# A change to a kernel

A Trainium2 kernel in raw Bass. Each change is traced through the code before it is run; then its result is given, and at the end why.

## The inputs

From the reference program:

~~~python
kernel_name = 'mk_decoder_preln_d1_seqx_r8_2d640b'
~~~

The reference program's inputs, by name, type and shape:

~~~text
x: float32 [8, 128, 512]
ctx_4096: float32 [8, 128, 512]
L0_attn_w_q: float32 [512, 4096]
L0_attn_w_k: float32 [512, 1024]
L0_attn_w_v: float32 [512, 1024]
L0_attn_w_o: float32 [4096, 512]
L0_ffn_gate_qweight: int32 [64, 1376]
L0_ffn_gate_scales: float16 [4, 1376]
L0_ffn_gate_zeros: int32 [4, 172]
L0_ffn_up_qweight: int32 [64, 1376]
L0_ffn_up_scales: float16 [4, 1376]
L0_ffn_up_zeros: int32 [4, 172]
L0_ffn_down_qweight: int32 [172, 512]
L0_ffn_down_scales: float16 [11, 512]
L0_ffn_down_zeros: int32 [11, 64]
~~~

## The kernel

This version passes the check below. Parts that the changes do not touch are left out, as marked.

~~~python
from contextlib import ExitStack
import concourse.bass as bass
from concourse import mybir
ALU = mybir.AluOpType
ACT = mybir.ActivationFunctionType
AX_X = mybir.AxisListType.X
F32 = mybir.dt.float32
F32R = mybir.dt.float32r
F16 = mybir.dt.float16
I32 = mybir.dt.int32
P = 128
EPS = 1e-5
MASKED = -1e30
NIBBLES = 8
PRIME = 2
def decoder_kernel(nc, x, ctx_in, w_q, w_k, w_v, w_o,
                   gate_q, gate_s, gate_z, up_q, up_s, up_z, down_q, down_s, down_z, out):
    NB, S, H = x.shape
    T = NB * S
    HC = H // P
    NG = w_k.shape[1] // P
    HG = w_q.shape[1] // w_k.shape[1]
    HALF = 512
    NH = T // HALF
    BH = HALF // S
    INTER = gate_q.shape[1]
    NT = (INTER + P - 1) // P
    SCALE = float(P) ** -0.5
    assert S == P and H == HALF and NH == 2 and HG == 4 and NG % 2 == 0
    HBLK = ["k", "v"] + [f"q{j}" for j in range(HG)]
    BLOCKS = [(u, 1) for u in HBLK] + [(u, 0) for u in HBLK]
# ... lines 32 to 41 stand in the diff
    with ExitStack() as stack:
        def sem(name):
            return stack.enter_context(nc.semaphore(name))
        def allocator(scope):
            return lambda name, shape, dt=F32: scope.enter_context(nc.sbuf_tensor(name, shape, dt))
        sb = allocator(stack)
        xacc = sb("xacc", [P, NB, H])
        xn = sb("xn", [P, 2, H])
# ... lines 50 to 62 left out
        f_w = sb("f_w", [P, 2, HC, P])
# ... lines 64 to 68 left out
        rowinv = sb("rowinv", [P, 2, HG])
# ... lines 70 to 72 left out
        xinv = sb("xinv", [P, 2])
        part_i = sb("part_i", [P, 1], I32)
        q_shift = sb("q_shift", [P, 1], I32)
        z_shift = sb("z_shift", [P, NIBBLES], I32)
# ... lines 77 to 82 stand in the diff
            xt_lo = sb("xt_lo", [P, HC, T], F32R)
            wq_hi = sb("wq_hi", [P, HG, HC, P], F32R)
            wq_lo = sb("wq_lo", [P, HG, HC, P], F32R)
# ... lines 86 to 93 left out
            wo_hi = sb("wo_hi", [P, HG, H], F32R)
            wo_lo = sb("wo_lo", [P, HG, H], F32R)
            qt = sb("qt", [P, HG, T])
            kt = sb("kt", [P, T])
            vt = sb("vt", [P, HALF])
            v_hi = sb("v_hi", [P, NB, P], F32R)
            v_lo = sb("v_lo", [P, NB, P], F32R)
            probs = sb("probs", [P, 2, HG, P])
            pt_hi = sb("pt_hi", [P, HG, P], F32R)
# ... lines 103 to 125 stand in the diff
        consts_pool = sem("consts_pool")
        consts_dve = sem("consts_dve")
# ... lines 128 to 134 left out
        ln_lo = [sem(f"ln_lo{i}") for i in range(3)]
        w_hi = sem("w_hi")
        w_lo = sem("w_lo")
        proj_done = sem("proj_done")
        proj_out = sem("proj_out")
        vt_done = sem("vt_done")
        vt_hi = sem("vt_hi")
        vt_lo = sem("vt_lo")
# ... lines 143 to 152 left out
        pv_done = sem("pv_done")
        athi_ready = sem("athi_ready")
# ... lines 155 to 160 stand in the diff
        xs_exp = sem("xs_exp")
        xs_inv = sem("xs_inv")
# ... lines 163 to 168 left out
        fw_ready = sem("fw_ready")
        fhi_ready = sem("fhi_ready")
        flo_ready = sem("flo_ready")
        gu_done = sem("gu_done")
        sig_ready = sem("sig_ready")
        gs_ready = sem("gs_ready")
        int_ready = sem("int_ready")
# ... lines 176 to 182 left out
        CTX_BLOCKS = NG * NBLK
        LAST = NG - 1
        ATT = NG * NB
        TILES = NB
        def weight(unit, raw=False):
# ... lines 188 to 193 left out
        def width(n):
            return min(P, INTER - n * P)
        block = stack.enter_context(nc.Block())
        @block.sync
        def _(sp):
# ... lines 199 to 223 left out
            def load_down(c):
# ... lines 225 to 228 left out
                sp.dma_start(f_s[0:w, r, 0].rearrange("p a b -> p (a b)"),
                             down_s[c:c + 1, :].to_broadcast([w, H])).then_inc(ld_f[r], 16)
                sp.dma_start(f_z[0:w, r, 0].rearrange("p a b -> p (a b)"),
                             down_z[c:c + 1, :].to_broadcast([w, H // NIBBLES])).then_inc(ld_f[r], 16)
            for b in range(NB):
                sp.dma_start(xacc[:, b, :], x[b]).then_inc(ld_x[b], 16)
                if b == BH - 1:
                    load_w("k", 0)
                    load_w("v", 0)
                    load_w("q", 0)
# ... lines 239 to 244 stand in the diff
                    sp.wait_ge(w_lo, before + 1)
                    load_w("k", g + 1)
                    sp.wait_ge(w_lo, before + 2)
                    load_w("v", g + 1)
                    sp.wait_ge(w_lo, before + 2 + HG)
# ... lines 250 to 257 stand in the diff
                load_ffn(n)
            for c in range(NT):
                done = 2 * (NT - 1) if c == 0 else 2 * NT + c - 1
                sp.wait_ge(fm_ready, done)
                sp.wait_ge(fw_ready, done)
                load_down(c)
            for b in range(NB):
                sp.wait_ge(y_ready, b + 1)
                sp.dma_start(out[b], xacc[:, b, :]).then_inc(stored, 16)
            sp.wait_ge(stored, 16 * NB)
        @block.tensor
        def _(pe):
            for s in (score_done, pt_done, pv_done, o_done, gu_done):
                pe.sem_inc(s, PRIME)
            def passes(dst, a_hi, a_lo, b_hi, b_lo, start, stop):
                pe.matmul(dst, a_hi, b_hi, start=start, stop=False)
                pe.matmul(dst, a_hi, b_lo, start=False, stop=False)
                return pe.matmul(dst, a_lo, b_hi, start=False, stop=stop)
            def turn_tile(bank, src):
                for c in range(HC):
                    mm = pe.transpose(psum[:, bank, c * P:(c + 1) * P], src[:, c * P:(c + 1) * P], ident[:])
                return mm
            def project(unit, n, bank):
                hi, lo = weight(unit)
                cols = slice(n * HALF, (n + 1) * HALF)
                for c in range(HC):
                    mm = passes(psum[:, bank, :], hi[:, c, :], lo[:, c, :], xt_hi[:, c, cols],
                                xt_lo[:, c, cols], c == 0, c == HC - 1)
                mm.then_inc(proj_done, 1)
            def turn_v():
                for k in range(BH):
                    mm = pe.transpose(psum[:, BK_VT, k * P:(k + 1) * P], vt[:, k * P:(k + 1) * P], ident[:])
                mm.then_inc(vt_done, 1)
            pe.wait_ge(consts_pool, 4)
            for b in range(NB):
# ... lines 293 to 296 left out
                if b >= BH:
                    i = b - BH
                    pe.wait_ge(ln_lo[0], max(BH, b - 1))
                    pe.wait_ge(w_lo, i + 1)
                    if i >= 2:
                        pe.wait_ge(proj_out, i - 1)
                    project(HBLK[i], 0, BK_PROJ[i % 2])
            pe.wait_ge(ln_lo[0], NB)
            pe.wait_ge(proj_out, 2)
            turn_v()
            for i in range(NB - BH, FIRST_BLOCKS):
# ... lines 308 to 350 stand in the diff
                for t in range(SLOTS):
                    if t < NB:
                        pe.wait_ge(masked, step + t + PRIME)
                        pe.wait_ge(proj_out, blocks + (0 if t < BH else len(HBLK)))
                        for j in range(HG):
                            mm = pe.matmul(psum[:, BK_S, j * P:(j + 1) * P],
                                           qt[:, j, t * P:(t + 1) * P], kt[:, t * P:(t + 1) * P],
                                           start=True, stop=True)
                        mm.then_inc(score_done, 1)
                    if 1 <= t <= NB:
                        u = t - 1
                        pe.wait_ge(prob_ready, step + u + 1)
                        pe.wait_ge(ptlo_ready, step + u + PRIME)
                        for j in range(HG):
                            mm = pe.transpose(psum[:, BK_T, j * P:(j + 1) * P], probs[:, u % 2, j, :], ident[:])
                        mm.then_inc(pt_done, 1)
                    if t in TURN_V and (more or TURN_V[t] == 1):
                        n = TURN_V[t]
                        i = BLOCKS.index(("v", n))
# ... lines 370 to 375 stand in the diff
                            continue
                        k = HBLK.index(unit)
                        pe.wait_ge(w_lo, g * UNITS + (k + 1 if n == 1 else FIRST_UNITS + HG + k + 1))
# ... lines 379 to 385 stand in the diff
                        pe.wait_ge(vt_lo, g * NH + (1 if u < BH else 2))
                        pe.wait_ge(atlo_ready, step + u + PRIME)
                        passes(psum[:, BK_PV, :], v_hi[:, u, :], v_lo[:, u, :],
# ... lines 389 to 437 stand in the diff
                                f_lo[0:w, r, m].rearrange("p a b -> p (a b)"), c == 0, c == NT - 1)
                    if c == NT - 1:
                        mm.then_inc(down_done, 1)
                if c < NT - 1:
                    mm.then_inc(gu_done, 1)
        @block.scalar
        def _(act):
# ... lines 445 to 450 left out
            def project_out(unit, n, bank):
                cols = slice(n * HALF, (n + 1) * HALF)
# ... lines 453 to 460 left out
            def normalise(b, k, dst):
                act.wait_ge(rstd_ready[k], b + 1)
                if b >= 2:
                    act.wait_ge(ln_turned[k], b - 1)
                act.activation(dst[:, b % 2, :], xacc[:, b, :], ACT.Identity, bias=shift[:, b:b + 1],
                               scale=rstd[:, b:b + 1]).then_inc(ln_ready[k], 1)
            for i in range(NB + 1):
# ... lines 468 to 473 left out
                if i >= BH + 2:
                    j = i - BH - 2
                    act.wait_ge(proj_done, j + 1)
                    project_out(HBLK[j], 0, BK_PROJ[j % 2])
            for i in range(NB - BH - 1, FIRST_BLOCKS):
                if i == 3:
                    act.wait_ge(vt_done, 1)
# ... lines 481 to 495 stand in the diff
                    if b >= 2:
                        act.wait_ge(xc_done, b - 1)
                    act.activation(xprobs[:, b % 2, :], psum[:, BK_XS, 0:P], ACT.Exp,
                                   bias=xneg[:, b % 2:b % 2 + 1], scale=SCALE,
# ... lines 500 to 515 stand in the diff
                    if 1 <= t <= NB:
                        u = t - 1
                        act.wait_ge(pt_done, step + u + 1 + PRIME)
                        act.wait_ge(pv_done, step + u + PRIME)
                        act.copy(pt_hi[:], psum[:, BK_T, :].rearrange("p (a b) -> p a b", a=HG)
                                 ).then_inc(pthi_ready, 1)
                    if t < NB:
                        act.wait_ge(neg_ready, step + t + 1)
# ... lines 524 to 528 left out
                    if t in TURN_V and (more or TURN_V[t] == 1):
                        n = TURN_V[t]
# ... lines 531 to 536 stand in the diff
                            continue
                        act.wait_ge(proj_done, blocks + i + 1)
                        if unit == "v":
                            act.wait_ge(vt_done, g * NH + (2 - n))
                        else:
# ... lines 542 to 548 stand in the diff
                        act.wait_ge(o_done, step + u - 1 + PRIME)
# ... lines 550 to 556 stand in the diff
                                act.wait_ge(ld_w["o"], g * 16 + 16)
                                act.wait_ge(o_done, step + PRIME)
                            split_first(unit)
                        elif more:
                            act.wait_ge(ld_w[unit[0]], g * 16 + 32)
                            act.wait_ge(proj_done, blocks + BLOCKS.index((unit, 1)) + 1)
                            split_first(unit)
            with act.Fori(0, LAST) as g:
# ... lines 565 to 577 stand in the diff
                act.copy(f_hi[:, r, m, :, 0:w], f_w[:, m, :, 0:w]).then_inc(fhi_ready, 1)
            def tile_weights(n, r, w):
                for m in range(2):
                    weight_first(n * 2 + m, r, m, n * 2 + m - 3, w)
            def down_weights(c):
                w, r, m = width(c), (NT + c) % 2, (c // 2) % 2
                act.wait_ge(fw_ready, 2 * NT + c + 1)
                act.wait_ge(gu_done, (2 * (NT - 2 + c % 2) + m + 1 if c < 4 else 2 * NT + c - 3) + PRIME)
                act.copy(f_hi[0:w, r, m], f_w[0:w, c % 2]).then_inc(fhi_ready, 1)
# ... lines 587 to 601 stand in the diff
            for n in range(NT - 3, NT):
                inner(n, n % 2, width(n))
                if n + 1 < NT:
                    tile_weights(n + 1, (n + 1) % 2, width(n + 1))
# ... lines 606 to 616 left out
        def _(pool):
# ... lines 618 to 634 left out
            def inverse_deviation(b, k):
                v, r, n = vareps[:, b:b + 1], rstd[:, b:b + 1], newton[:, b:b + 1]
                pool.wait_ge(var_ready[k], b + 1)
                after(pool.tensor_scalar(v, meanvar[:, b, 1:2], EPS, 1.0, ALU.add, ALU.mult))
                after(pool.tensor_tensor(r, v, halfneg[:], ALU.pow))
                after(pool.tensor_tensor(n, r, r, ALU.mult))
                after(pool.tensor_tensor(n, n, v, ALU.mult))
                after(pool.tensor_scalar(n, n, -0.5, 1.5, ALU.mult, ALU.add))
                after(pool.tensor_tensor(r, r, n, ALU.mult))
                pool.tensor_scalar(shift[:, b:b + 1], meanvar[:, b, 0:1], r, -1.0, ALU.mult,
                                   ALU.mult).then_inc(rstd_ready[k], 1)
# ... lines 646 to 655 left out
            def group(g, more):
                step, n = g * NB, 0
                for t in range(SLOTS):
                    if t < NB:
                        pool.wait_ge(inv_ready, step + t + 1)
                        pool.tensor_tensor(probs[:, t % 2], probs[:, t % 2],
                                           rowinv[:, t % 2, :].unsqueeze(2).to_broadcast([P, HG, P]),
                                           ALU.mult).then_inc(prob_ready, 1)
                    for unit in SPLIT.get(t, ()):
# ... lines 665 to 682 stand in the diff
                                   ALU.mult).then_inc(fw_ready, 1)
            def second(unit, m, r, w):
                pool.wait_ge(fhi_ready, unit + 1)
                pool.tensor_tensor(f_lo[:, r, m, :, 0:w], f_w[:, m, :, 0:w],
                                   f_hi[:, r, m, :, 0:w].bitcast(F32), ALU.subtract).then_inc(flo_ready, 1)
            with pool.Fori(0, LAST) as g:
                group(g, True)
# ... lines 690 to 699 stand in the diff
                    scaled(n * 2 + m, m, r, w)
                for m in range(2):
                    second(n * 2 + m, m, r, w)
            def down_weights(c):
                w, r, unit, m = width(c), (NT + c) % 2, 2 * NT + c, c % 2
                pool.wait_ge(fm_ready, unit + 1)
                pool.wait_ge(flo_ready, unit - 1)
                pool.tensor_tensor(f_w[0:w, m], f_m[0:w, m], f_s[0:w, r, 0], ALU.mult).then_inc(fw_ready, 1)
                pool.wait_ge(fhi_ready, unit + 1)
                k = (c // 2) % 2
                pool.tensor_tensor(f_lo[0:w, r, k], f_w[0:w, m], f_hi[0:w, r, k].bitcast(F32),
                                   ALU.subtract).then_inc(flo_ready, 1)
            def inner_second(n, w):
                pool.wait_ge(inthi_ready, n + 1)
                at = bass.ds(n, 1)
# ... lines 715 to 723 stand in the diff
                if n + 1 < NT:
                    tile_weights(n + 1, (n + 1) % 2, width(n + 1))
                else:
                    down_weights(0)
                inner_second(n, width(n))
# ... lines 729 to 731 left out
        def _(dve):
# ... lines 733 to 739 left out
            def count(b, k):
                after(dve.bn_stats(stats[:, b, :], xacc[:, b, :]))
                dve.bn_aggr(meanvar[:, b, :], stats[:, b, :]).then_inc(var_ready[k], 1)
            def tile_second(b, k, hi, lo, bank):
                dve.wait_ge(ln_hi[k], b + 1)
                cols = slice(b * P, (b + 1) * P)
                dve.tensor_tensor(lo[:, :, cols], psum[:, bank, :].rearrange("p (c t) -> p c t", c=HC),
                                  hi[:, :, cols].bitcast(F32), ALU.subtract).then_inc(ln_lo[k], 1)
# ... lines 748 to 756 left out
            def v_second(n):
                dve.tensor_tensor(v_lo[:, n * BH:(n + 1) * BH, :],
                                  psum[:, BK_VT, :].rearrange("p (a b) -> p a b", a=BH),
                                  v_hi[:, n * BH:(n + 1) * BH, :].bitcast(F32),
                                  ALU.subtract).then_inc(vt_lo, 1)
            dve.wait_ge(vt_hi, 1)
            v_second(0)
            def cross_max(t):
                b = t - AT_SIM
                if 0 <= b < NB:
                    r = slice(b % 2, b % 2 + 1)
                    dve.wait_ge(xs_done, b + 1)
# ... lines 769 to 777 stand in the diff
                    r = slice(b % 2, b % 2 + 1)
                    dve.wait_ge(xs_exp, b + 1)
                    dve.reciprocal(xinv[:, r], xsum[:, r]).then_inc(xs_inv, 1)
# ... lines 781 to 788 stand in the diff
                                      ALU.add).then_inc(x_added, 1)
                    dve.wait_ge(x_added, b + 1)
# ... lines 791 to 797 stand in the diff
                        dve.wait_ge(pt_done, step + t - 1 + PRIME)
                        dve.tensor_tensor(probs[:, r], psum[:, BK_S, :].rearrange("p (a b) -> p a b", a=HG),
                                          causal[:].unsqueeze(1).to_broadcast([P, HG, P]),
                                          ALU.add).then_inc(masked, 1)
                        dve.wait_ge(masked, step + t + 1 + PRIME)
                        dve.tensor_reduce(rowmax[:, r, :], probs[:, r], AX_X, ALU.max).then_inc(maxed, 1)
                        dve.wait_ge(maxed, step + t + 1)
                        dve.tensor_scalar(negmax[:, r, :], rowmax[:, r, :], -SCALE, None,
                                          ALU.mult).then_inc(neg_ready, 1)
                    if 1 <= t <= NB:
                        u = t - 1
                        dve.wait_ge(pthi_ready, step + u + 1)
                        dve.tensor_tensor(pt_lo[:], psum[:, BK_T, :].rearrange("p (a b) -> p a b", a=HG),
# ... lines 811 to 826 stand in the diff
                    if 1 <= t <= NB:
                        u = t - 1
                        dve.wait_ge(athi_ready, step + u + 1)
# ... lines 830 to 841 stand in the diff
            def unpack(m, r, w, loads, unit, group_step, free, down=False):
                dve.wait_ge(ld_f[r], loads)
                if down:
                    q, z = f_q[0:w, r, 0], f_z[0:w, r, 0].rearrange("p a b -> p (a b)")
                    zn, dst = f_zn[0:w].rearrange("p a b -> p (a b)"), f_m[0:w, m]
                    zb = z.unsqueeze(2).to_broadcast([w, H // NIBBLES, NIBBLES])
                    zo = zn.rearrange("p (a b) -> p a b", b=NIBBLES)
                    sh = z_shift[0:w].unsqueeze(1).to_broadcast([w, H // NIBBLES, NIBBLES])
                    zn = f_zn[0:w]
                    rows = w
                else:
                    zw = w // NIBBLES
                    q, z = f_q[:, r, m, :, 0:w], f_z[:, r, m, :, 0:zw]
                    zn, dst = f_zn[:, :, 0:w], f_m[:, m, :, 0:w]
                    zb = z.unsqueeze(3).to_broadcast([P, HC, zw, NIBBLES])
                    zo = zn.rearrange("p c (a b) -> p c a b", b=NIBBLES)
                    sh = z_shift[:].unsqueeze(1).unsqueeze(1).to_broadcast([P, HC, zw, NIBBLES])
                    rows = P
                if free:
                    dve.wait_ge(fm_ready, unit)
                dve.tensor_scalar(q, q, q_shift[0:rows, 0:1], 15, ALU.logical_shift_right,
                                  ALU.bitwise_and).then_inc(fq_step, 1)
                dve.tensor_tensor(zo, zb, sh, ALU.logical_shift_right).then_inc(fq_step, 1)
                dve.wait_ge(fq_step, group_step + 2)
                dve.tensor_scalar(zn, zn, 15, None, ALU.bitwise_and).then_inc(fq_step, 1)
                dve.wait_ge(fq_step, group_step + 3)
                if not isinstance(unit, int) or unit >= 2:
                    dve.wait_ge(fw_ready, unit - 1)
                dve.scalar_tensor_tensor(dst, q, -1.0, zn, ALU.add, ALU.subtract).then_inc(fm_ready, 1)
# ... lines 871 to 882 stand in the diff
            def down_weights(c):
                r = (NT + c) % 2
                tiles = (NT + 1 - r) // 2
# ... lines 886 to 903 stand in the diff
                    tile_weights(n + 2, n % 2, width(n + 2), (n + 2) // 2)
                else:
                    down_weights(n + 2 - NT)
                inner(n, n % 2, width(n))
            for c in range(2, NT):
# ... lines 909 to 931 left out
~~~

## The check

Each version is built for the chip and then run in the instruction-level simulator with its race detector on. The run must end, and the outputs must be finite and agree with the reference within bounds. A version can fail by a data race, a semaphore race, a deadlock, NaN or inf, wrong values, a read of memory that it has not written, or a refusal by the build. The simulator fills memory that was never written with NaN and refuses most reads of bytes that still belong to an earlier tile.

## Change 1, to the kernel above

~~~diff
--- before.py
+++ after.py
@@ -32,10 +32,15 @@
     NBLK = len(BLOCKS)
     FILL = {0: [0, 1], 1: [2, 3], 2: [4], 3: [5], 4: [6], 5: [7], 6: [8], 7: [9], 8: [10], 9: [11]}
     TURN_V = {1: 1, 6: 0}
-    CTX_FILL = {4: [0, 1, 2, 3], 5: [4, 5, 6, 7]}
+    CTX_FILL = {t: (2 * (t - 2), 2 * (t - 2) + 1) for t in range(2, 2 + NB // 2)}
     SLOTS = NB + 2
-    AT_NORM2, AT_SIM, AT_CONTEXT, AT_NORM3, AT_SECOND3 = 4, 5, 6, 7, 8
-    ALL_SLOTS = NB + AT_SECOND3
+    AT_NORM2, AT_SIM, AT_NORM3 = 3, 4, 6
+    ALL_SLOTS = NB + AT_NORM3
+    EARLY = 4
+    EARLY_TILES = 2
+    EARLY_UNPACK = {1: 0, 2: 1, 3: 2, 4: 3}
+    EARLY_SCALE = {2: 0, 3: 1, 5: 2, 6: 3}
+    EARLY_SECOND = {4: 0, 5: 1, 6: 2, 7: 3}
     SPLIT = {0: ["o0", "o1"], 1: ["o2", "o3"], 2: ["k"], 3: ["v"], 4: ["q0"], 5: ["q1"], 6: ["q2"], 7: ["q3"]}
     FIRST_UNITS = len(HBLK)
     UNITS = len(HBLK) + HG
@@ -77,6 +82,9 @@
         psum = stack.enter_context(nc.psum_tensor("psum", [P, 8, HALF], F32))
         BK_S, BK_T, BK_PV, BK_O, BK_VT, BK_PROJ = 0, 1, 2, 3, 4, (5, 6)
         BK_XT, BK_XS, BK_XC, BK_FT = BK_VT, 7, 5, 6
+        CTX_BANK = [BK_XS] * 4 + [BK_FT] * 4
+        def gate_up_bank(r, m, h):
+            return 4 * h + 2 * r + m
         with ExitStack() as scope:
             sb = allocator(scope)
             xt_hi = sb("xt_hi", [P, HC, T], F32R)
@@ -103,23 +111,24 @@
             pt_lo = sb("pt_lo", [P, HG, P], F32R)
             at_hi = sb("at_hi", [P, 2, HG, P], F32R)
             at_lo = sb("at_lo", [P, 2, HG, P], F32R)
+            cx = sb("cx", [P, NB, H])
         with ExitStack() as scope:
             sb = allocator(scope)
-            cx = sb("cx", [P, NB, H])
-            cxt = sb("cxt", [P, HC, T])
-            query_t = sb("query_t", [P, 2, HC, P])
-            xprobs = sb("xprobs", [P, 2, P])
-        with ExitStack() as scope:
-            sb = allocator(scope)
-            int_hi = sb("int_hi", [P, NT, T], F32R)
             ft_hi = sb("ft_hi", [P, HC, T], F32R)
             ft_lo = sb("ft_lo", [P, HC, T], F32R)
-            int_lo = sb("int_lo", [P, NT, T], F32R)
             f_hi = sb("f_hi", [P, 2, 2, HC, P], F32R)
             f_lo = sb("f_lo", [P, 2, 2, HC, P], F32R)
+            with ExitStack() as cross_scope:
+                sb = allocator(cross_scope)
+                cxt = sb("cxt", [P, HC, T])
+                query_t = sb("query_t", [P, 2, HC, P])
+                xprobs = sb("xprobs", [P, 2, P])
+            sb = allocator(scope)
             f_sig = sb("f_sig", [P, T])
             f_int = sb("f_int", [P, T])
             y16 = sb("y16", [P, 2, H], F16)
+            int_hi = sb("int_hi", [P, NT, T], F32R)
+            int_lo = sb("int_lo", [P, NT, T], F32R)
         ld_x = [sem(f"ld_x{b}") for b in range(NB)]
         ld_w = {k: sem(f"ld_w{k}") for k in "qkvo"}
         ld_cx = sem("ld_cx")
@@ -155,6 +164,8 @@
         atlo_ready = sem("atlo_ready")
         o_done = sem("o_done")
         o_added = sem("o_added")
+        cx_turned = sem("cx_turned")
+        cx_out = sem("cx_out")
         xs_done = sem("xs_done")
         xs_max = sem("xs_max")
         xs_neg = sem("xs_neg")
@@ -239,6 +250,7 @@
             load_w("o", 0)
             load_ffn(0)
             load_ffn(1)
+            sp.dma_start(cx[:], ctx_in.rearrange("b c s -> c b s")).then_inc(ld_cx, 16)
             for g in range(NG):
                 before = g * UNITS + (0 if g == 0 else HG)
                 if g + 1 < NG:
@@ -250,8 +262,6 @@
                     load_w("q", g + 1)
                     sp.wait_ge(w_lo, g * UNITS + FIRST_UNITS + HG)
                     load_w("o", g + 1)
-            sp.wait_ge(proj_done, CTX_BLOCKS)
-            sp.dma_start(cx[:], ctx_in.rearrange("b c s -> c b s")).then_inc(ld_cx, 16)
             for n in range(2, NT):
                 sp.wait_ge(fm_ready, 2 * (n - 1))
                 sp.wait_ge(fw_ready, 2 * (n - 1))
@@ -308,43 +318,63 @@
                 pe.wait_ge(w_lo, i + 1)
                 pe.wait_ge(proj_out, i - 1)
                 project(HBLK[i], 0, BK_PROJ[i % 2])
-            def cross_first(t):
-                for b in CTX_FILL.get(t, ()):
+            def out_heads(g, u):
+                step = g * NB
+                pe.wait_ge(atlo_ready, step + u + 1 + PRIME)
+                pe.wait_ge(w_lo, g * UNITS + FIRST_UNITS + HG)
+                pe.wait_ge(o_added, step + u + PRIME)
+                for j in range(HG):
+                    mm = passes(psum[:, BK_O, :], at_hi[:, u % 2, j, :], at_lo[:, u % 2, j, :],
+                                wo_hi[:, j, :], wo_lo[:, j, :], j == 0, j == HG - 1)
+                mm.then_inc(o_done, 1)
+            def turn_context(t, k):
+                if t in CTX_FILL:
+                    b = CTX_FILL[t][k]
                     if b == 0:
                         pe.wait_ge(ld_cx, 16)
-                    pe.wait_ge(proj_out, CTX_BLOCKS + b - 1)
-                    turn_tile(BK_PROJ[b % 2], cx[:, b, :]).then_inc(proj_done, 1)
+                    elif CTX_BANK[b] == CTX_BANK[b - 1]:
+                        pe.wait_ge(cx_out, b)
+                    else:
+                        pe.wait_ge(proj_out, CTX_BLOCKS)
+                    turn_tile(CTX_BANK[b], cx[:, b, :]).then_inc(cx_turned, 1)
+            def cross_scores(t):
                 b = t - AT_SIM
                 if 0 <= b < NB:
                     pe.wait_ge(ln_hi[1], b + 1)
-                    pe.wait_ge(proj_out, CTX_BLOCKS + b + 1)
+                    pe.wait_ge(cx_out, max(b + 1, CTX_BANK.index(BK_FT)))
                     if b >= 1:
                         pe.wait_ge(xs_exp, b)
                     for c in range(HC):
                         mm = pe.matmul(psum[:, BK_XS, 0:P], query_t[:, b % 2, c, :],
                                        cxt[:, c, b * P:(b + 1) * P], start=(c == 0), stop=(c == HC - 1))
                     mm.then_inc(xs_done, 1)
+            def turn_queries(t):
                 b = t - AT_NORM2
                 if 0 <= b < NB:
                     pe.wait_ge(ln_ready[1], b + 1)
                     if b >= 1:
                         pe.wait_ge(ln_hi[1], b)
+                    else:
+                        pe.wait_ge(vt_lo, NG * NH)
                     turn_tile(BK_XT, xn[:, b % 2, :]).then_inc(ln_turned[1], 1)
-            def cross_second(t):
-                b = t - AT_CONTEXT
+            def cross_output(t):
+                b = t - AT_SIM
                 if 0 <= b < NB:
                     pe.wait_ge(xs_prob, b + 1)
                     if b == 0:
-                        pe.wait_ge(proj_out, CTX_BLOCKS + NB)
+                        pe.wait_ge(proj_out, CTX_BLOCKS)
                     else:
                         pe.wait_ge(x_added, b)
                     pe.matmul(psum[:, BK_XC, :], xprobs[:, b % 2, :], cx[:, b, :],
                               start=True, stop=True).then_inc(xc_done, 1)
+            def turn_third(t):
                 b = t - AT_NORM3
                 if 0 <= b < NB:
                     pe.wait_ge(ln_ready[2], b + 1)
                     if b >= 1:
                         pe.wait_ge(ln_lo[2], b)
+                    else:
+                        pe.wait_ge(cx_out, NB)
                     turn_tile(BK_FT, xm[:, b % 2, :]).then_inc(ln_turned[2], 1)
             def group(g, more):
                 step, blocks = g * NB, g * NBLK + FIRST_BLOCKS
@@ -370,6 +400,8 @@
                         pe.wait_ge(proj_out, blocks + i + 1)
                         pe.wait_ge(vt_lo, g * NH + (2 - n))
                         turn_v()
+                    if not more:
+                        turn_context(t, 0)
                     for i in FILL[t]:
                         unit, n = BLOCKS[i]
                         if n == 0 and not more:
@@ -379,7 +411,10 @@
                         pe.wait_ge(proj_out, blocks + i - 1)
                         project(unit, n, BK_PROJ[i % 2])
                     if not more:
-                        cross_first(t)
+                        cross_scores(t)
+                        if t >= EARLY:
+                            out_heads(g, t - 2)
+                        turn_queries(t)
                     if 1 <= t <= NB:
                         u = t - 1
                         pe.wait_ge(ptlo_ready, step + u + 1 + PRIME)
@@ -389,49 +424,59 @@
                                pt_hi[:].rearrange("p a b -> p (a b)"), pt_lo[:].rearrange("p a b -> p (a b)"),
                                True, True).then_inc(pv_done, 1)
                     if not more:
-                        cross_second(t)
-                    if t >= 2:
-                        u = t - 2
-                        pe.wait_ge(atlo_ready, step + u + 1 + PRIME)
-                        pe.wait_ge(w_lo, g * UNITS + FIRST_UNITS + HG)
-                        pe.wait_ge(o_added, step + u + PRIME)
-                        for j in range(HG):
-                            mm = passes(psum[:, BK_O, :], at_hi[:, u % 2, j, :], at_lo[:, u % 2, j, :],
-                                        wo_hi[:, j, :], wo_lo[:, j, :], j == 0, j == HG - 1)
-                        mm.then_inc(o_done, 1)
+                        turn_context(t, 1)
+                        cross_output(t)
+                        turn_third(t)
+                    if t >= 2 and (more or t < EARLY):
+                        out_heads(g, t - 2)
             with pe.Fori(0, LAST) as g:
                 group(g, True)
             group(LAST, False)
+            def gate_up(n, r, w, m, h):
+                pe.wait_ge(flo_ready, n * 2 + m + 1)
+                for c in range(HC):
+                    cols = slice(h * HALF, (h + 1) * HALF)
+                    mm = passes(psum[0:w, gate_up_bank(r, m, h), :], f_hi[:, r, m, c, 0:w],
+                                f_lo[:, r, m, c, 0:w], ft_hi[:, c, cols], ft_lo[:, c, cols],
+                                c == 0, c == HC - 1)
+                if h == NH - 1:
+                    mm.then_inc(gu_done, 1)
+            def inner_tile(n, r, w):
+                pe.wait_ge(int_ready, n + PRIME - 1)
+                for m in range(2):
+                    for h in range(NH):
+                        gate_up(n, r, w, m, h)
             for t in range(SLOTS, ALL_SLOTS):
-                cross_first(t)
-                cross_second(t)
+                cross_scores(t)
+                turn_queries(t)
+                k = t - SLOTS
+                if k == 0:
+                    pe.wait_ge(ln_lo[2], BH)
+                    pe.wait_ge(o_added, ATT + PRIME)
+                if k < EARLY_TILES * 2:
+                    gate_up(k // 2, k // 2, P, k % 2, 0)
+                cross_output(t)
+                turn_third(t)
             pe.wait_ge(ln_lo[2], NB)
-            def gate_up(n, r, w):
+            for n in range(EARLY_TILES):
                 for m in range(2):
-                    pe.wait_ge(flo_ready, n * 2 + m + 1)
-                    if m == 0:
-                        pe.wait_ge(int_ready, n + PRIME - 1)
-                    for h in range(NH):
-                        for c in range(HC):
-                            cols = slice(h * HALF, (h + 1) * HALF)
-                            mm = passes(psum[0:w, 4 * r + 2 * m + h, :], f_hi[:, r, m, c, 0:w],
-                                        f_lo[:, r, m, c, 0:w], ft_hi[:, c, cols], ft_lo[:, c, cols],
-                                        c == 0, c == HC - 1)
-                    mm.then_inc(gu_done, 1)
-            with pe.Fori(0, (NT - 3) // 2) as pair:
+                    gate_up(n, n, P, m, 1)
+            with pe.Fori(0, (NT - 3 - EARLY_TILES) // 2) as pair:
                 for r in range(2):
-                    gate_up(pair * 2 + r, r, P)
+                    inner_tile(pair * 2 + EARLY_TILES + r, r, P)
             for n in range(NT - 3, NT):
-                gate_up(n, n % 2, width(n))
+                inner_tile(n, n % 2, width(n))
+            last_r = (NT - 1) % 2
+            free_last = [gate_up_bank(last_r, m, h) for h in range(NH) for m in range(2)]
+            free_first = [b for b in range(NB) if b not in free_last]
             for c in range(NT):
                 w, r, m = width(c), (NT + c) % 2, (c // 2) % 2
                 pe.wait_ge(flo_ready, 2 * NT + c + 1)
                 pe.wait_ge(intlo_ready, c + 1 + PRIME)
-                for k in range(NB):
-                    b = (k + BH) % NB if c == 0 else k
-                    if c == 0 and k == 0:
+                for b in free_first + free_last if c == 0 else range(NB):
+                    if c == 0 and b == free_first[0]:
                         pe.wait_ge(int_ready, NT - 1 + PRIME)
-                    if c == 0 and b == 0:
+                    if c == 0 and b == free_last[0]:
                         pe.wait_ge(int_ready, NT + PRIME)
                     mm = passes(psum[:, b, :], int_hi[0:w, c, b * P:(b + 1) * P], int_lo[0:w, c, b * P:(b + 1) * P],
                                 f_hi[0:w, r, m].rearrange("p a b -> p (a b)"),
@@ -481,15 +526,13 @@
                     v_first(0)
                 act.wait_ge(proj_done, i + 1)
                 project_out(HBLK[i], 0, BK_PROJ[i % 2])
-            def cross_first(t):
-                b = t - AT_NORM2
-                if 0 <= b < NB:
-                    normalise(b, 1, xn)
-                for b in CTX_FILL.get(t, ()):
-                    act.wait_ge(proj_done, CTX_BLOCKS + b + 1)
+            def context_first(t, k):
+                if t in CTX_FILL:
+                    b = CTX_FILL[t][k]
+                    act.wait_ge(cx_turned, b + 1)
                     act.copy(cxt[:, :, b * P:(b + 1) * P],
-                             psum[:, BK_PROJ[b % 2], :].rearrange("p (c t) -> p c t", c=HC)
-                             ).then_inc(proj_out, 1)
+                             psum[:, CTX_BANK[b], :].rearrange("p (c t) -> p c t", c=HC)).then_inc(cx_out, 1)
+            def cross_exp(t):
                 b = t - AT_SIM
                 if 0 <= b < NB:
                     act.wait_ge(xs_neg, b + 1)
@@ -500,16 +543,24 @@
                                    accum_out=xsum[:, b % 2:b % 2 + 1]).then_inc(xs_exp, 1)
                 b = t - AT_NORM2
                 if 0 <= b < NB:
+                    normalise(b, 1, xn)
+            def queries_out(t):
+                b = t - AT_NORM2
+                if 0 <= b < NB:
                     act.wait_ge(ln_turned[1], b + 1)
                     if b >= 2:
                         act.wait_ge(xs_done, b - 1)
                     act.copy(query_t[:, b % 2], psum[:, BK_XT, :].rearrange("p (c t) -> p c t", c=HC)
                              ).then_inc(ln_hi[1], 1)
-            def cross_second(t):
+            def third(t):
                 b = t - AT_NORM3
                 if 0 <= b < NB:
                     normalise(b, 2, xm)
                     tile_first(b, 2, ft_hi, BK_FT)
+            def early_first(unit):
+                act.wait_ge(fw_ready, unit + 1)
+                act.wait_ge(proj_done, CTX_BLOCKS)
+                act.copy(f_hi[:, unit // 2, unit % 2], f_w[:, unit % 2]).then_inc(fhi_ready, 1)
             def group(g, more):
                 step, blocks = g * NB, g * NBLK + FIRST_BLOCKS
                 for t in range(SLOTS):
@@ -531,6 +582,8 @@
                         act.wait_ge(vt_done, g * NH + (3 - n))
                         act.wait_ge(pv_done, step + (0 if n == 1 else BH) + PRIME)
                         v_first(n)
+                    if not more:
+                        context_first(t, 0)
                     for i in FILL[t]:
                         unit, n = BLOCKS[i]
                         if n == 0 and not more:
@@ -542,7 +595,8 @@
                             act.wait_ge(score_done, step + (0 if n == 1 else BH) + PRIME)
                         project_out(unit, n, BK_PROJ[i % 2])
                     if not more:
-                        cross_first(t)
+                        cross_exp(t)
+                        queries_out(t)
                     if 1 <= t <= NB:
                         u = t - 1
                         act.wait_ge(pv_done, step + u + 1 + PRIME)
@@ -550,7 +604,10 @@
                         act.copy(at_hi[:, u % 2], psum[:, BK_PV, :].rearrange("p (a b) -> p a b", a=HG)
                                  ).then_inc(athi_ready, 1)
                     if not more:
-                        cross_second(t)
+                        context_first(t, 1)
+                        third(t)
+                        if t in EARLY_SECOND:
+                            early_first(EARLY_SECOND[t])
                     for unit in SPLIT.get(t, ()):
                         if unit[0] == "o":
                             if unit == "o0":
@@ -565,13 +622,9 @@
                 group(g, True)
             group(LAST, False)
             for t in range(SLOTS, ALL_SLOTS):
-                cross_first(t)
-                cross_second(t)
-                if t == SLOTS:
-                    act.wait_ge(o_done, ATT + PRIME)
-                    for m in range(2):
-                        act.wait_ge(fw_ready, m + 1)
-                        act.copy(f_hi[:, 0, m], f_w[:, m]).then_inc(fhi_ready, 1)
+                cross_exp(t)
+                queries_out(t)
+                third(t)
             def weight_first(unit, r, m, before, w):
                 act.wait_ge(fw_ready, unit + 1)
                 act.wait_ge(gu_done, before + PRIME)
@@ -587,15 +640,20 @@
             def inner(n, r, w):
                 act.wait_ge(gu_done, n * 2 + 1 + PRIME)
                 act.wait_ge(int_ready, n + PRIME)
-                gate = psum[0:w, 4 * r:4 * r + 2, :].rearrange("p a b -> p (a b)")
-                act.activation(f_sig[0:w, :], gate, ACT.Sigmoid).then_inc(sig_ready, 1)
+                act.activation(f_sig[0:w, :].rearrange("p (a b) -> p a b", a=NH),
+                               psum[0:w, 2 * r:8:4, :], ACT.Sigmoid).then_inc(sig_ready, 1)
             def inner_first(n, w):
                 act.wait_ge(int_ready, n + 1 + PRIME)
                 act.copy(int_hi[0:w, bass.ds(n, 1), :].rearrange("p a b -> p (a b)"),
                          f_int[0:w, :]).then_inc(inthi_ready, 1)
-            with act.Fori(0, (NT - 3) // 2) as pair:
+            inner(0, 0, P)
+            tile_weights(2, 0, P)
+            inner_first(0, P)
+            inner(1, 1, P)
+            inner_first(1, P)
+            with act.Fori(0, (NT - 3 - EARLY_TILES) // 2) as pair:
                 for r in range(2):
-                    n = pair * 2 + r
+                    n = pair * 2 + EARLY_TILES + r
                     inner(n, r, P)
                     tile_weights(n + 1, 1 - r, P)
                     inner_first(n, P)
@@ -665,18 +723,23 @@
                         if unit[0] == "o" or more:
                             n += 1
                             split_second(unit, g * UNITS + FIRST_UNITS + n)
-                    if not more and t == 3:
-                        scaled(0, 0, 0, P)
-                        scaled(1, 1, 0, P)
                     if not more:
                         cross(t)
+                        if t in EARLY_SECOND:
+                            unit = EARLY_SECOND[t]
+                            second(unit, unit % 2, unit // 2, P)
+                        if t in EARLY_SCALE:
+                            unit = EARLY_SCALE[t]
+                            if unit >= 2:
+                                pool.wait_ge(flo_ready, unit - 1)
+                            scaled(unit, unit % 2, unit // 2, P)
             def cross(t):
+                b = t - AT_NORM3 + 1
+                if 0 <= b < NB:
+                    inverse_deviation(b, 2)
                 b = t - AT_NORM2 + 1
                 if 0 <= b < NB:
                     inverse_deviation(b, 1)
-                b = t - AT_CONTEXT
-                if 0 <= b < NB:
-                    inverse_deviation(b, 2)
             def scaled(unit, m, r, w):
                 pool.wait_ge(fm_ready, unit + 1)
                 pool.tensor_tensor(f_w[:, m, :, 0:w], f_m[:, m, :, 0:w], f_s[:, r, m, :, 0:w],
@@ -690,10 +753,6 @@
             group(LAST, False)
             for t in range(SLOTS, ALL_SLOTS):
                 cross(t)
-                if t == SLOTS:
-                    pool.wait_ge(o_done, ATT + PRIME)
-                    second(0, 0, 0, P)
-                    second(1, 1, 0, P)
             def tile_weights(n, r, w):
                 for m in range(2):
                     pool.wait_ge(flo_ready, n * 2 + m - 1)
@@ -715,9 +774,12 @@
                 pool.tensor_tensor(int_lo[0:w, at, :].rearrange("p a b -> p (a b)"), f_int[0:w, :],
                                    int_hi[0:w, at, :].rearrange("p a b -> p (a b)").bitcast(F32),
                                    ALU.subtract).then_inc(intlo_ready, 1)
-            with pool.Fori(0, (NT - 3) // 2) as pair:
+            tile_weights(2, 0, P)
+            inner_second(0, P)
+            inner_second(1, P)
+            with pool.Fori(0, (NT - 3 - EARLY_TILES) // 2) as pair:
                 for r in range(2):
-                    n = pair * 2 + r
+                    n = pair * 2 + EARLY_TILES + r
                     tile_weights(n + 1, 1 - r, P)
                     inner_second(n, P)
             for n in range(NT - 3, NT):
@@ -769,9 +831,6 @@
                     dve.tensor_reduce(xmax[:, r], psum[:, BK_XS, 0:P], AX_X, ALU.max).then_inc(xs_max, 1)
                     dve.wait_ge(xs_max, b + 1)
                     dve.tensor_scalar(xneg[:, r], xmax[:, r], -SCALE, None, ALU.mult).then_inc(xs_neg, 1)
-                b = t - AT_SECOND3
-                if 0 <= b < NB:
-                    tile_second(b, 2, ft_hi, ft_lo, BK_FT)
             def cross_inverse(t):
                 b = t - AT_SIM
                 if 0 <= b < NB:
@@ -781,8 +840,16 @@
                     dve.wait_ge(xs_inv, b + 1)
                     dve.tensor_scalar(xprobs[:, b % 2, :], xprobs[:, b % 2, :], xinv[:, r], None,
                                       ALU.mult).then_inc(xs_prob, 1)
+            def third_second(t):
+                b = t - AT_NORM3
+                if 0 <= b < NB:
+                    tile_second(b, 2, ft_hi, ft_lo, BK_FT)
+            def add_heads(g, u):
+                dve.wait_ge(o_done, g * NB + u + 1 + PRIME)
+                dve.tensor_tensor(xacc[:, u, :], psum[:, BK_O, :], xacc[:, u, :],
+                                  ALU.add).then_inc(o_added, 1)
             def cross_last(t):
-                b = t - AT_CONTEXT
+                b = t - AT_NORM3 + 1
                 if 0 <= b < NB:
                     dve.wait_ge(xc_done, b + 1)
                     dve.tensor_tensor(xacc[:, b, :], psum[:, BK_XC, :], xacc[:, b, :],
@@ -791,7 +858,7 @@
                     count(b, 2)
             def group(g, more):
                 step = g * NB
-                for t in range(SLOTS + 1):
+                for t in range(SLOTS + 1 if more else SLOTS):
                     if t < NB:
                         r = t % 2
                         dve.wait_ge(score_done, step + t + 1 + PRIME)
@@ -811,16 +878,21 @@
                                           pt_hi[:].bitcast(F32), ALU.subtract).then_inc(ptlo_ready, 1)
                     if not more:
                         cross_max(t)
-                    if t >= 3:
-                        u = t - 3
-                        dve.wait_ge(o_done, step + u + 1 + PRIME)
-                        dve.tensor_tensor(xacc[:, u, :], psum[:, BK_O, :], xacc[:, u, :],
-                                          ALU.add).then_inc(o_added, 1)
+                    if t >= 3 and (more or t < EARLY):
+                        add_heads(g, t - 3)
                     if t < NB:
                         dve.wait_ge(exp_done, step + t + 1)
                         dve.reciprocal(rowinv[:, t % 2, :], rowsum[:, t % 2, :]).then_inc(inv_ready, 1)
                     if not more:
                         cross_inverse(t)
+                        if t > AT_SIM:
+                            cross_last(t)
+                        if EARLY - 1 <= t < SLOTS:
+                            if t >= EARLY:
+                                add_heads(g, t - 2)
+                            dve.wait_ge(o_added, step + t - (1 if t >= EARLY else 2) + PRIME)
+                            for b in range(t - 2 if t > EARLY else t - 3, t - 1 if t >= EARLY else t - 2):
+                                count(b, 1)
                     if t in TURN_V and (more or TURN_V[t] == 1):
                         dve.wait_ge(vt_hi, g * NH + (3 - TURN_V[t]))
                         v_second(TURN_V[t])
@@ -830,12 +902,10 @@
                         dve.tensor_tensor(at_lo[:, u % 2], psum[:, BK_PV, :].rearrange("p (a b) -> p a b", a=HG),
                                           at_hi[:, u % 2].bitcast(F32), ALU.subtract).then_inc(atlo_ready, 1)
                     if not more:
-                        if t >= 3:
-                            dve.wait_ge(o_added, step + t - 2 + PRIME)
-                            count(t - 3, 1)
-                        cross_last(t)
-                        if t in (1, 2):
-                            unpack(t - 1, 0, P, TILE_LOADS, t - 1, 3 * (t - 1), t > 1)
+                        third_second(t)
+                        if t in EARLY_UNPACK:
+                            unit = EARLY_UNPACK[t]
+                            unpack(unit % 2, unit // 2, P, TILE_LOADS, unit, 3 * unit, unit > 0)
             dve.wait_ge(consts_dve, 1)
             TILE_LOADS = 16 * 2 * (HC + 2)
             DOWN_LOADS = 16 * 3
@@ -871,12 +941,15 @@
             with dve.Fori(0, LAST) as g:
                 group(g, True)
             group(LAST, False)
-            for t in range(SLOTS + 1, ALL_SLOTS + 1):
+            for t in range(SLOTS, ALL_SLOTS):
                 cross_max(t)
                 cross_inverse(t)
                 cross_last(t)
-            for m in range(2):
-                unpack(m, 1, P, TILE_LOADS, 2 + m, 6 + 3 * m, True)
+                third_second(t)
+                k = t - SLOTS
+                if k < 4:
+                    unpack(k % 2, k // 2, P, 2 * TILE_LOADS, 4 + k, 3 * (4 + k), True)
+            assert ALL_SLOTS - SLOTS == 4
             def tile_weights(n, r, w, uses):
                 for m in range(2):
                     unpack(m, r, w, uses * TILE_LOADS + TILE_LOADS, n * 2 + m, n * 6 + 3 * m, True)
@@ -886,18 +959,21 @@
                 loads = tiles * TILE_LOADS + (c // 2 + 1) * DOWN_LOADS
                 unpack(c % 2, r, width(c), loads, 2 * NT + c, 6 * NT + 3 * c, True, down=True)
             def inner(n, r, w):
-                gate = psum[0:w, 4 * r:4 * r + 2, :].rearrange("p a b -> p (a b)")
-                up = psum[0:w, 4 * r + 2:4 * r + 4, :].rearrange("p a b -> p (a b)")
+                gate, up = psum[0:w, 2 * r:8:4, :], psum[0:w, 2 * r + 1:8:4, :]
+                sig = f_sig[0:w, :].rearrange("p (a b) -> p a b", a=NH)
+                product = f_int[0:w, :].rearrange("p (a b) -> p a b", a=NH)
                 dve.wait_ge(sig_ready, n + 1)
-                dve.tensor_tensor(f_sig[0:w, :], gate, f_sig[0:w, :], ALU.mult).then_inc(gs_ready, 1)
+                dve.tensor_tensor(sig, gate, sig, ALU.mult).then_inc(gs_ready, 1)
                 dve.wait_ge(gs_ready, n + 1)
                 dve.wait_ge(gu_done, n * 2 + 2 + PRIME)
                 dve.wait_ge(intlo_ready, n + PRIME)
-                dve.tensor_tensor(f_int[0:w, :], up, f_sig[0:w, :], ALU.mult).then_inc(int_ready, 1)
-            with dve.Fori(0, (NT - 3) // 2) as pair:
+                dve.tensor_tensor(product, up, sig, ALU.mult).then_inc(int_ready, 1)
+            for n in range(EARLY_TILES):
+                inner(n, n, P)
+            with dve.Fori(0, (NT - 3 - EARLY_TILES) // 2) as pair:
                 for r in range(2):
-                    n = pair * 2 + r
-                    tile_weights(n + 2, r, P, pair + 1)
+                    n = pair * 2 + EARLY_TILES + r
+                    tile_weights(n + 2, r, P, pair + 2)
                     inner(n, r, P)
             for n in range(NT - 3, NT):
                 if n + 2 < NT:
~~~

### Trace

1. Hunks in order.
- Constants: CTX_FILL becomes {2:(0,1), 3:(2,3), 4:(4,5), 5:(6,7)}. AT_NORM2, AT_SIM, AT_NORM3 become 3, 4, 6. ALL_SLOTS becomes 14. EARLY=4 and the EARLY_* tables are new.
- PSUM: CTX_BANK is 7 x4 then 6 x4, and gate_up_bank = 4h+2r+m.
- SBUF: cx joins the attention scope. ft_*, f_hi, f_lo lead the second scope, then cxt, query_t, xprobs under f_sig and the rest.
- Semaphores: cx_turned and cx_out are new.
- Sync: the cx load moves ahead of the group loop.
- PE: out_heads, turn_context and the cross pieces are reordered, and the gate/up halves are split.
- ACT: context_first, cross_exp, queries_out, third, early_first, and peeled inner tiles.
- Pool: early scaled/second, inverse_deviation timing, peeled tiles.
- DVE: add_heads, count, third_second, early unpack, strided inner views, loop bounds.

2. Space and aliasing. In the second scope ft_hi (16384 B), ft_lo (16384 B), f_hi (8192 B) and f_lo (8192 B) match xt_hi, xt_lo, wq_hi and wq_lo in size and order. Could f_hi be written while wq_hi is read? early_first holds `act.wait_ge(proj_done, CTX_BLOCKS)`, and context turns no longer increment proj_done, so every projection is complete. Pool's f_lo write follows through fhi_ready. cxt starts at byte 49152 of the scope, over lines 86-93, which are left out, so that overlap and the space total cannot be settled here.

3. Context turns. At t=2, b=0 waits ld_cx>=16 and writes bank 7. b=1 waits cx_out>=1, b=2 waits 2, b=3 waits 3. At t=4, b=4 moves to bank 6 under proj_out>=CTX_BLOCKS, and block 5 (5%2=1, bank 6) was the last projection there. Scores for b=0 share bank 7 and wait cx_out>=max(1,4)=4, so ACT has read all four contexts. Those lines hold for the banks.

4. Head additions on DVE in group LAST, run by hand. Two places add:
`if t >= 3 and (more or t < EARLY): add_heads(g, t - 3)` and, later in the same trip, `if t >= EARLY: add_heads(g, t - 2)`.
- With more=False, t=3: the first gives u=0. The second is skipped since 3<4.
- t=4: is the first true? t<EARLY is 4<4, false. The second gives u=2.
- t=5 gives u=3, and so on to t=9, u=7.
The tiles added are 0,2,3,4,5,6,7. Tile 1 has no addition. The loop is now `range(SLOTS + 1 if more else SLOTS)`, and the later loop over 10..13 calls only cross pieces and third_second, so nothing supplies it.

5. Does PE agree? `if t >= 2 and (more or t < EARLY): out_heads(g, t - 2)` gives u=0 at t=2 and u=1 at t=3. `if t >= EARLY` gives u=2 at t=4 and on to u=7 at t=9. PE therefore produces all eight tiles, one by one, in BK_O.

6. Counts, with step = 8*LAST and PRIME=2. Is o_added exactly step+2 on entry? Each earlier group has more=True and adds u=0..7 at t=3..10, which is 8 increments. The priming line is not printed, but the waits fix its value: the passing code waited step+t-2+PRIME after adding u=t-3, and PE waits step+u+PRIME before tile u. Both agree with a prime of 2.
- t=3: DVE waits o_done>=step+3, which PE's tile 0 gives. o_added becomes step+3. `step + t - 2 + PRIME` = step+3 passes, and count(0,1) runs.
- PE t=3: out_heads(1) waits o_added>=step+1+2 = step+3, passes, and o_done becomes step+4.
- PE t=4: out_heads(2) waits o_added>=step+2+2 = step+4. The value is step+3.
- DVE t=4: its next increment of o_added is add_heads(g,2), which first waits o_done>=step+2+1+2 = step+5. The value is step+4.
PE waits for DVE's second addition, and DVE waits for PE's third product. Each is blocked in its own queue.

7. Could another line raise either count? o_added is incremented in add_heads, and o_done in out_heads. Even if PE passed, DVE's next wait at t=4 is `step + t - 1 + PRIME` = step+5, while only two additions of this group would exist (step+4). `count` over range(1,3) also expects tile 1 to be finished. Three separate lines assume three additions by that point, so the miscount lies in the bound on the first call.

8. Does anything stop the run sooner? Pool's cross(2) calls inverse_deviation(0,1), which waits var_ready[1]>=1 from DVE t=3. That DVE trip needs score_done for t=3. PE t=3 asks prob_ready>=step+3 for transposing u=2, which Pool issues before cross(2). ACT's exp for t=3 precedes its normalise(0). DVE's count(0,1) precedes its at_lo and its unpack of unit 2, whose fw_ready>=1 comes from Pool's scaled(0) after cross(2). The chain moves through t=3.

9. Early unpack buffers. Unit 1 waits fm_ready>=1. Unit 2 waits fw_ready>=1 before it overwrites f_m half 0, which Pool read for unit 0. Unit 3 comes at t=4, after the stuck point. No race appears in the part that runs.

10. Later places. gate/up for r=0 use banks 0,1,4,5 and for r=1 banks 2,3,6,7. `psum[0:w, 2*r:8:4, :]` picks 0 and 4, or 2 and 6, as meant. The early h=0 halves use banks 0 to 3, after o_added>=ATT+2. That wait would itself be one short, since group LAST yields 7 additions. ACT and DVE are both allowed PSUM reads, so these views are legal. `range(2, NT-3)` in pairs needs NT odd, as before.

11. Weighing. The miscount is certain on every schedule, because it is a circular wait between two in-order queues in group LAST at t=4. The unseen layout under cxt and the space total remain possible faults but are not shown. The forecast is a hang: PE held on o_added>=step+4 and DVE held on o_done>=step+5, with the missing addition for tile 1 as the cause.

Verdict before the run: it deadlocks (chance of passing: 3 in 100).

### Result

The version deadlocked.

~~~text
DeadlockException: Deadlock detected!
simulate(): machine quiescent with 49 timeline(s) still parked — deadlock:
  core 0 I-1254: parked on SemWait { wait: SyncWait { sync_type: semaphore, id: 156, ant_name: Some("o_added"), wait_mode: sem_ge_imm, wait_value: Some(60), wait_reg: None }, receive_overhead_ns: 29 }
  core 0 I-147: parked on SemWait { wait: SyncWait { sync_type: semaphore, id: 171, ant_name: Some("fw_ready"), wait_mode: sem_ge_imm, wait_value: Some(2), wait_reg: None }, receive_overhead_ns: 0 }
  core 0 I-2657: parked on SemWait { wait: SyncWait { sync_type: semaphore, id: 121, ant_name: Some("rstd_ready1"), wait_mode: sem_ge_imm, wait_value: Some(2), wait_reg: None }, receive_overhead_ns: 8 }
~~~

## Trying a fix

Steps 4 and 6 found it. With `step` 56, `o_added` at 60 is PE's wait before tile 2. `rstd_ready1` at 2 is ACT's `normalise(1, 1)`, starved behind it; `fw_ready` at 2 is likely SP's `load_ffn(2)` wait. Tile 1 needs its addition from the first call, at t=4.

~~~diff
--- before.py
+++ after.py
@@ -879,5 +879,5 @@
                     if not more:
                         cross_max(t)
-                    if t >= 3 and (more or t < EARLY):
+                    if t >= 3 and (more or t <= EARLY):
                         add_heads(g, t - 3)
                     if t < NB:
~~~

At t=4 DVE now adds tile 1, raising `o_added` to 60, so PE issues tile 2, whose addition makes 61, the value awaited before counts 1 and 2. Eight additions end at 66, which is `ATT + PRIME`. PE's own bound already gives eight products. The remaining risk is a fault hidden behind t=4, in the early weights, the context buffers over left-out lines, or the peeled tiles; the printed waits traced there close, so passing is likely. Chance of passing: 85 in 100.

The patched version passed the check.

The run confirms that the missing addition of tile 1 held the kernel, and that no second fault showed once it was supplied; the patched version was not run on a chip. The patch cures the fault, adds no wait beyond the one on `o_done` that the restored `add_heads` call brings with it, and gives up no part of the change. "Tile 1 needs its addition from the first call, at t=4" is too strong: another place ahead of DVE's `add_heads(g, 2)` can serve. The printed lines show no second place to mend.

## Why change 1 failed

The rule comes from the code's own counts: each product that PE leaves in `BK_O` must be added once, in order, before PE issues the next. Before the change one lag, t-3, covered all eight tiles, because `range(SLOTS + 1)` ran one trip past PE's last product. A chip would hang too (not run): the Trainium skill's page on debugging hangs lists unsatisfiable semaphore waits as a cause, and ScalarE and VectorE queues are strict FIFO while TensorE's matmuls stay in program order.

The trace in hindsight. Steps 4 to 6 decided it, and they hold on the additions, PE's products and the circular wait. Step 8 is false in "The chain moves through t=3": Pool parks there in `cross(3)`, whose b is 1, on `var_ready[1]` at 2. That is a consequence of the same missing tile, so the cause stands. Step 7 overcounts in "Three separate lines assume three additions by that point": only DVE's wait for step+5 and `count` over range(1,3) do, while PE's wait before tile 2 asks for two. Step 4 is inexact in saying that the later loop over 10..13 calls only cross pieces and `third_second`: it also calls `unpack`, which adds no tile, so the conclusion holds. Step 10's second shortfall is real: 56+2+7 = 65 against `ATT + PRIME` = 66. The patched version lacks it, since it adds tile 1. Step 2 rested on left-out lines. The run reached the simulator, so the space total fitted, and the pass of the patched version showed no fault in the overlap under `cxt`. The prime in step 6 was inferred from waits, and the parked value agrees.

To carry over. When a loop's lag changes part way, as here from t-3 to t-2 at `EARLY`, list the tile indices each engine handles on both sides of the switch. Producer and consumer must cover the same tiles, and every threshold must match that count.
